# A change to a kernel

A Trainium2 kernel in raw Bass. Each change is traced through the code before it is run; then its result is given, and at the end why.

## The inputs

From the reference program:

~~~python
kernel_name = 'mk_gnn_ffn_d2_gnn_r32_84ba40'
~~~

The reference program's inputs, by name, type and shape:

~~~text
x: float32 [3125, 256]
src: int32 [50000]
dst: int32 [50000]
edge_attr_3: float32 [50000, 3]
edge_weight: float32 [50000]
L0_gnn_weight: float32 [256, 256]
L0_gnn_learnable_diag: float32 [256]
L0_gnn_bias: float32 [256]
L0_ffn_gate_w: float32 [256, 16]
L0_ffn_gate_b: float32 [16]
L0_ffn_w1: float32 [16, 256, 512]
L0_ffn_b1: float32 [16, 512]
L0_ffn_w2: float32 [16, 512, 256]
L0_ffn_b2: float32 [16, 256]
L0_ffn_gamma: float32 [256]
L0_ffn_beta: float32 [256]
L1_gnn_W: float32 [256, 256]
L1_gnn_a_src: float32 [8, 32]
L1_gnn_a_dst: float32 [8, 32]
L1_gnn_edge_W: float32 [256, 3]
L1_gnn_edge_b: float32 [256]
L1_gnn_bias: float32 [256]
L1_ffn_W1: float32 [256, 1024]
L1_ffn_b1: float32 [1024]
L1_ffn_Wg: float32 [1024, 8]
L1_ffn_bg: float32 [8]
L1_ffn_Wd: float32 [8, 1024, 256]
L1_ffn_bd: float32 [8, 256]
~~~

## The kernel

This version passes the check below. Parts that the changes do not touch are left out, as marked.

~~~python
import concourse.bass as bass
from concourse import mybir
from concourse.alu_op_type import AluOpType as ALU
from contextlib import ExitStack, contextmanager
F32 = mybir.dt.float32
I32 = mybir.dt.int32
BF16 = mybir.dt.bfloat16
ACT = mybir.ActivationFunctionType
AX = mybir.AxisListType.X
P = 128
N = 3125
C = 256
KC = C // P
NT = (N + P - 1) // P
NPAD = NT * P
E = 50000
EP, EJ = 125, 400
# ... lines 18 to 22 left out
E1, F1 = 8, 1024
FC0, FC1 = F0 // P, F1 // P
S0 = (2 * NPAD + E0 * (P - 1)) // P
S1 = (NPAD + E1 * (P - 1)) // P
# ... lines 27 to 29 left out
BG = 4
# ... lines 31 to 37 left out
        self.eng, self.sem, self.base, self.n = eng, sem, 0, 0
# ... lines 39 to 49 left out
class Pool_:
    def __init__(self, nc, ctx, tag):
        self.nc, self.ctx, self.tag = nc, ctx, tag
    def sb(self, name, shape, dt=F32):
        return self.ctx.enter_context(self.nc.sbuf_tensor(f"{self.tag}_{name}", shape, dt))
    def ps(self, name, shape, dt=F32):
        return self.ctx.enter_context(self.nc.psum_tensor(f"{self.tag}_{name}", shape, dt))
    def sem(self, name):
        sem = self.nc.alloc_semaphore(f"{self.tag}_{name}")
        self.ctx.callback(spent.append, sem)
        return sem
# ... lines 61 to 82 left out
        def _(pool):
            nc.gpsimd.iota(cst["iota"][:], pattern=[[1, P]], base=0, channel_multiplier=0,
                           allow_small_or_imprecise_dtypes=True).then_inc(s_pool, 1)
            nc.gpsimd.iota(ip[:], pattern=[[0, 1]], base=0, channel_multiplier=1,
                           allow_small_or_imprecise_dtypes=True).then_inc(s_pool, 1)
        @block.vector
        def _(dve):
            link = Chain(dve, s_chain)
            dve.wait_ge(s_pool, 2)
            link(nc.vector.tensor_scalar(cst["lower"][:], cst["iota"][:], ip[:, 0:1], None, ALU.is_gt))
            link(nc.vector.tensor_scalar(cst["ident"][:], cst["iota"][:], ip[:, 0:1], None, ALU.is_equal))
            link(nc.vector.tensor_copy(cst["identb"][:], cst["ident"][:]))
            link(nc.vector.memset(cst["ones"][:], 1.0))
# ... lines 96 to 122 left out
def plan_edges(nc, a, A, cst, ek, rec1, tab1, mtab, mask, seen, buckets, starts, gbs, ewz, x, s_x, mean, scale, unsorted, dump):
    K = NT
    count, before = a.sb("count", [P, 2, K]), a.sb("before", [P, K])
    src, dst, nxt = (a.sb(m, [P, EJ], I32) for m in ("src", "dst", "nxt"))
    ew, attr, part, down = a.sb("ew", [P, EJ]), a.sb("attr", [P, EJ, 3]), a.sb("part", [P, EJ], I32), a.sb("down", [P, EJ])
# ... lines 128 to 140 left out
        a.sem(m) for m in ("edge", "over", "act", "std", "wide", "row", "seen"))
    s_wn, s_bias, s_turned, s_enc, s_zero, s_split, s_out = (
        a.sem(m) for m in ("wn", "bias", "turned", "enc", "zero", "split", "out"))
    s_src, s_dst, s_in, s_next, s_falls, s_fell, s_clear, s_keys, s_of, s_pos, s_none = (
        a.sem(m) for m in ("src", "dst", "in", "next", "falls", "fell", "clear", "keys", "of", "pos", "none"))
    full = (NT - 1) * P
    with nc.Block() as block:
        @block.scalar
        def _(act):
            nc.scalar.dma_start(wn[:], A["L1_gnn_edge_W"].rearrange("(o p) c -> p o c", p=P)).then_inc(s_wn, 16)
            nc.scalar.dma_start(enc[3:4, :], A["L1_gnn_edge_b"].unsqueeze(0)).then_inc(s_bias, 16)
# ... lines 152 to 167 left out
            act.wait_ge(s_x, 32)
# ... lines 169 to 180 left out
        def _(pool):
            nc.gpsimd.memset(nxt[:], N).then_inc(s_clear, 1)
            nc.gpsimd.memset(x[:, NT - 1, :], 0.0).then_inc(s_clear, 1)
            nc.gpsimd.memset(rec1[:EP, :, 5], 1.0).then_inc(s_of, 1)
            nc.gpsimd.iota(dump[:].rearrange("p a q -> p (a q)"), pattern=[[P, 3 * BG * G]], base=DUMP, channel_multiplier=1,
                           allow_small_or_imprecise_dtypes=True).then_inc(s_none, 1)
            nc.gpsimd.iota(edge[:], pattern=[[-2, K]], base=1, channel_multiplier=0,
                           allow_small_or_imprecise_dtypes=True).then_inc(s_edge, 1)
            pool.wait_ge(s_edge, 1)
            nc.gpsimd.tensor_scalar(edge[:], edge[:], 0.5, None, ALU.mult).then_inc(s_edge, 1)
            nc.gpsimd.memset(eps[:], EPS).then_inc(s_edge, 1)
            nc.gpsimd.memset(ewz[:], 0.0).then_inc(s_zero, 1)
            nc.gpsimd.memset(fill[:], 0.0).then_inc(s_fill, 1)
            pool.wait_ge(s_fill, 1)
            nc.gpsimd.memset(fill[:, :, 1], -1.0).then_inc(s_fill, 1)
            nc.gpsimd.memset(zero[:], 0.0).then_inc(s_fill, 1)
        @block.vector
        def _(dve):
# ... lines 199 to 205 left out
            V.tensor_copy(of[1], part[:EP]).then_inc(s_keys, 1)
# ... lines 207 to 251 left out
        def _(pe):
            pe.wait_ge(s_wn, 16)
            for o in range(KC):
                last = nc.tensor.transpose(turned[0:3, o * P:(o + 1) * P], wn[:, o, :], cst["ident"][:])
            last.then_inc(s_turned, 1)
            pe.wait_ge(s_count, 1)
            nc.tensor.matmul(below_ps[:, 0:K], cst["lower"][:EP, :], count[:EP, 0, :], start=True, stop=True)
            nc.tensor.matmul(total_ps[0][:, 0:K], cst["ones"][:EP, :], count[:EP, 0, :], start=True, stop=True).then_inc(s_sums, 1)
            for k in range(K):
                pe.wait_ge(s_seen, k + 1)
                last = nc.tensor.matmul(pos_ps[:EP, 0:EJ], cst["ident"][:EP, 0:EP], seen[:EP, k, :],
                                        start=(k == 0), stop=(k == K - 1))
            last.then_inc(s_pos, 1)
            pe.wait_ge(s_falls, 1)
            pe.wait_ge(s_enc, 1)
            nc.tensor.matmul(turned[0:1, C:C + 1], cst["ones"][:EP, 0:1], falls[:EP], start=True, stop=True).then_inc(s_fell, 1)
            pe.wait_ge(s_count, 2)
            nc.tensor.matmul(total_ps[1][:, 0:K], cst["ones"][:EP, :], count[:EP, 1, :], start=True, stop=True).then_inc(s_sums, 1)
            for k in range(2):
                pe.wait_ge(s_wide, k + 1)
                for m in range(2):
                    last = nc.tensor.transpose(row_ps[k][:, m * P:m * P + NG], wide[k][0:NG, m, :], cst["ident"][0:NG, 0:NG])
                last.then_inc(s_row, 1)
        @block.sync
        def _(sp):
# ... lines 277 to 283 left out
            sp.dma_start(nxt[EP - 1:EP, 0:EJ - 1], A["dst"][last + 1:E].unsqueeze(0)).then_inc(s_next, 16)
            sp.dma_start(x[:, 0:NT - 1, :], A["x"][0:full].rearrange("(t p) c -> p t c", p=P)).then_inc(s_x, 16)
            sp.dma_start(x[0:N - full, NT - 1, :], A["x"][full:N]).then_inc(s_x, 16)
# ... lines 287 to 293 left out
            for q in range(G):
                for i in range(3):
                    at = q * 32 + i * PF
                    for j in range(3):
                        sp.dma_start(ewz[at + 3 * j:at + 3 * j + 3, q, :], encb[0:3, i, :]).then_inc(s_out, 16)
                    sp.dma_start(ewz[at + 9:at + 10, q, :], encb[3:4, i, :]).then_inc(s_out, 16)
# ... lines 300 to 303 left out
            sp.wait_ge(s_out, 16 * 12 * G)
def order_edges(nc, a, cst, rec, table, mask, seen, unsorted):
# ... lines 306 to 308 left out
    part, digit, pos = a.sb("part", [P, EJ], I32), a.sb("digit", [P, EJ]), a.sb("pos", [P, EJ], I32)
    before, count, total, base = (a.sb(m, [P, NT]) for m in ("before", "count", "total", "base"))
# ... lines 311 to 315 left out
    s_full, s_free = [a.sem(f"full{s}") for s in range(2)], [a.sem(f"free{s}") for s in range(2)]
    with nc.Block() as block:
        @block.vector
        def _(dve):
            with guarded(dve, only_if):
                link, V = Chain(dve, s_chain), nc.vector
                for d, (shift, K) in enumerate(digits):
# ... lines 323 to 351 left out
                    with dve.Fori(1, turns) as i:
                        for s2 in range(2):
                            dve.wait_ge(s_free[s2], i * (16 * B) + done)
                            V.tensor_copy(ix[s2][:EP], pos[:EP, bass.ds(i * (2 * B) + s2 * B, B)]).then_inc(s_full[s2], 1)
                            V.tensor_copy(rw[s2][:EP], rec[:EP, bass.ds(i * (2 * B) + s2 * B, B), :]).then_inc(s_full[s2], 1)
        @block.tensor
        def _(pe):
            with guarded(pe, only_if):
                for d, (shift, K) in enumerate(digits):
                    pe.wait_ge(s_count, d + 1)
                    nc.tensor.matmul(below_ps[:, 0:K], cst["lower"][:EP, :], count[:EP, 0:K], start=True, stop=True)
                    nc.tensor.matmul(total_ps[:, 0:K], cst["ones"][:EP, :], count[:EP, 0:K], start=True, stop=True).then_inc(s_sums, 1)
        @block.gpsimd
        def _(pool):
            with guarded(pool, only_if):
                for d in range(len(digits)):
                    with pool.Fori(0, turns) as i:
                        for s in range(2):
                            pool.wait_ge(s_full[s], (i + 1) * 2 + d * turns * 2)
                            pool.sem_inc(s_begin, 1)
                            for b in range(B):
                                nc.gpsimd.indirect_dma_start(
                                    table, bass.IndirectOffsetOnAxis(ap=ix[s][:EP, b:b + 1], axis=0),
                                    rw[s][:EP, b, :], None).then_inc(s_free[s], 16)
                    for s in range(2):
                        pool.wait_ge(s_free[s], (d + 1) * turns * 16 * B)
        @block.sync
        def _(sp):
            with guarded(sp, only_if):
                for d in range(len(digits)):
                    for s in range(2):
                        sp.wait_ge(s_free[s], (d + 1) * turns * 16 * B)
                    if d + 1 < len(digits):
                        sp.dma_start(rec[:EP], table[0:E].rearrange("(p j) r -> p j r", p=EP)).then_inc(s_back, 16)
                        sp.wait_ge(s_back, 16 * (d + 1))
def message_rows(nc, a, A, cst, n, tab1, starts, buckets, gbs, dump, mtab, etab, segtab, ix1, penn, wts, s_w1, s_wts,
                 x, mean, scale, agg):
    H8 = H
    RO, RL, ES, SR = 4, 7, 8, 3 * BG
    RS, late = RO + RL, E0 // 2
# ... lines 392 to 414 left out
        a.sem(m) for m in ("shift", "n", "agg", "here", "sum", "took", "bias"))
    s_rows = [a.sem(f"rows{s}") for s in range(RS)]
    s_tile, s_free = [a.sem(f"tile{s}") for s in range(8)], [a.sem(f"free{s}") for s in range(RS)]
    s_store, s_segst = [a.sem(f"store{s}") for s in range(ES)], [a.sem(f"segst{s}") for s in range(2)]
# ... lines 419 to 427 left out
    with nc.Block() as block:
        @block.sync
        def _(sp):
# ... lines 431 to 439 left out
            def store(g):
                sp.wait_ge(s_eth, g + 1)
                sp.dma_start(etab[g], et[g % ES][:]).then_inc(s_store[g % ES], 16)
# ... lines 443 to 446 left out
            def load_sums(g):
# ... lines 448 to 452 left out
                sp.dma_start(rw[g % RS][:].rearrange("p q r -> p (q r)"),
                             mtab[bass.ds(at, GE), :].rearrange("(p q) r -> p (q r)", p=P)).then_inc(s_rows[g % RS], 16)
            for g in range(9):
                load(g)
            for g in range(NG):
# ... lines 458 to 462 left out
                if g % 6 == 5 and g // 6 < late:
                    e = g // 6
                    sp.dma_start(wts["w1"][:, e], A["L0_ffn_w1"][e].rearrange("(k p) f -> p k f", p=P)).then_inc(s_w1, 16)
# ... lines 466 to 470 left out
            for e in range(late, E0):
                sp.dma_start(wts["w1"][:, e], A["L0_ffn_w1"][e].rearrange("(k p) f -> p k f", p=P)).then_inc(s_w1, 16)
            for k in range(ES):
                sp.wait_ge(s_store[k], 16 * ((NG - k + ES - 1) // ES))
# ... lines 475 to 477 left out
        def _(dve):
            link, V = Chain(dve, s_chain), nc.vector
            def records(t):
# ... lines 481 to 489 left out
                part, spare = low[:, 0:len(gs)], dump[:, t % 3 * BG:t % 3 * BG + len(gs)]
                link(V.tensor_tensor(part, pos, spare, ALU.subtract))
                link(V.tensor_tensor(part, part, real, ALU.mult))
                V.tensor_tensor(ix[:, gs[0]:gs[-1] + 1, :], part, spare, ALU.add).then_inc(s_ix, 1)
            def attributes(t):
# ... lines 495 to 506 left out
                part = low[:, 0:len(gs)]
                link(V.scalar_tensor_tensor(part, rows[:, at, :, 0], spot[:, 1:2], rows[:, at, :, 5], ALU.add, ALU.mult))
                link(V.tensor_scalar(ix1[:, gs[0]:gs[-1] + 1, :], part, spot[:, 0:1], None, ALU.add))
            def hots(g):
                if g >= ES:
                    dve.wait_ge(s_store[g % ES], 16 * (g // ES))
# ... lines 513 to 544 left out
            def take(g):
                b = dve.value_load(hgb[0:1, g:g + 1], min_val=0, max_val=NT - 1)
                to = agg[:, bass.ds(b, 1), :].rearrange("p a c -> p (a c)")
                dve.wait_ge(s_sum, g + 1)
                V.tensor_tensor(to, to, p_m[g % 2][:, 0, :], ALU.add).then_inc(s_took, 1)
# ... lines 550 to 588 left out
        def _(pe):
            T = nc.tensor
            def turn(g):
                t, k, to = g // BG, g % BG, p_hot[g % 2]
# ... lines 593 to 659 left out
        def _(act):
            S = nc.scalar
            def copy_turned(g):
# ... lines 663 to 666 left out
                if g >= ES:
                    act.wait_ge(s_store[g % ES], 16 * (g // ES))
# ... lines 669 to 718 left out
        def _(pool):
            nc.gpsimd.memset(agg[:], 0.0).then_inc(s_agg, 1)
            for g in range(NG):
                pool.wait_ge(s_ix, g // BG + 1)
                pool.wait_ge(s_id, g + 1)
                pool.wait_ge(s_rw, g + 1)
                pool.sem_inc(s_go, 1)
                for q in range(G):
                    nc.gpsimd.indirect_dma_start(
                        mtab, bass.IndirectOffsetOnAxis(ap=ix[:, g, q:q + 1], axis=0),
                        rw[g % RS][:, q, :], None).then_inc(s_free[g % RS], 16)
            landed(pool)
TB = 5
TURNS = NT // TB
# ... lines 733 to 737 left out
def row_broadcast(sp, to, vec, sem):
    sp.dma_start(to, vec.unsqueeze(0).broadcast_to([P] + list(vec.shape))).then_inc(sem, 16)
# ... lines 740 to 780 left out
def nodes0(nc, a, cst, wts, s_wts, x, n, agg, ntab, logits):
# ... lines 782 to 789 left out
    s_store = [a.sem(f"store{s}") for s in two]
    AHEAD, BEHIND = 2, 8
    with nc.Block() as block:
        @block.sync
        def _(sp):
            for c in range(TURNS):
                sp.wait_ge(s_n, (c + 1) * TB)
                sp.dma_start(ntab[c * TB * P:(c + 1) * TB * P].rearrange("(t p) c -> p t c", p=P),
                             nn[c % 2][:]).then_inc(s_store[c % 2], 16)
            for k in two:
                sp.wait_ge(s_store[k], 16 * ((TURNS - k + 1) // 2))
        @block.vector
        def _(dve):
# ... lines 803 to 813 left out
            def normalized(c):
                norm.scale(dve, link, V, c)
                if c >= 2:
                    dve.wait_ge(s_store[c % 2], 16 * (c // 2))
# ... lines 818 to 839 left out
            dve.wait_ge(s_took, TURNS)
# ... lines 841 to 888 left out
        def _(act):
            S = nc.scalar
            def copy_turned(i):
                act.wait_ge(s_t, i + 1)
                if i >= 2:
                    act.wait_ge(s_o, i - 1)
                S.copy(xt[i % 2][:], p_t[i % 2][:, 0:C]).then_inc(s_xt, 1)
            def copy_gate(i):
                act.wait_ge(s_g, i + 1)
                if i >= 2:
                    act.wait_ge(s_l, i - 1)
                S.copy(xg[i % 2][:], p_g[i % 2][:, 0:C]).then_inc(s_xg, 1)
            act.wait_ge(s_b, 1)
            S.copy(wts["b1t"][:].rearrange("p e f -> p (e f)"), p_b[:, 0:E0 * FC0]).then_inc(s_b1, 1)
            for i in range(NT + BEHIND):
                if i < NT:
                    copy_turned(i)
                if i % TB == 0 and 0 < i // TB <= TURNS:
                    norm.root(act, S, i // TB - 1)
                if 0 <= i - BEHIND + 1 < NT:
                    copy_gate(i - BEHIND + 1)
            act.wait_ge(s_b1, 1)
def gate(nc, tag, cst, logits, K, keys, weights):
    ranks = len(weights)
    with ExitStack() as ctx:
# ... lines 914 to 917 left out
        with nc.Block() as block:
            @block.vector
            def _(dve):
                link, V = Chain(dve, s_chain), nc.vector
                link(V.tensor_scalar(rev[:], cst["iota"][:, 0:K], -1.0, float(K), ALU.mult, ALU.add))
                for r in range(ranks):
                    key = keys[:, r * NT:(r + 1) * NT]
                    link(V.tensor_reduce(top[r][:], logits[:], AX, ALU.max))
                    link(V.tensor_tensor(eq[:], logits[:], bc(top[r][:], 2, K), ALU.is_equal))
# ... lines 927 to 929 left out
                    if r < ranks - 1:
                        link(V.tensor_tensor(eq[:], bc(cst["iota"][:, 0:K], 1, NT), bc(key, 2, K), ALU.is_equal))
                        link(V.scalar_tensor_tensor(logits[:], eq[:], -BIG, logits[:], ALU.mult, ALU.add))
# ... lines 933 to 938 left out
                else:
                    V.tensor_tensor(logits[:], logits[:], bc(top[0][:], 2, K), ALU.subtract).then_inc(s_arg, 1)
                    dve.wait_ge(s_exp, 1)
                    link(V.tensor_reduce(weights[0], logits[:], AX, ALU.add))
                    link(V.reciprocal(weights[0], weights[0]))
            @block.scalar
            def _(act):
                act.wait_ge(s_arg, 1)
                to = top[1] if ranks == 2 else logits
                nc.scalar.activation(to[:], to[:], ACT.Exp).then_inc(s_exp, 1)
def route(nc, a, cst, keys, ranks, K, S, experts, gather_at, scatter_at, first_load=None):
    J = ranks * NT
# ... lines 951 to 953 left out
    before, count, groups, ends, base = (a.sb(m, [P, K]) for m in ("before", "count", "groups", "ends", "base"))
    ti, posf, posi, part = a.sb("ti", [P, K], I32), a.sb("posf", [P, J]), a.sb("posi", [P, J], I32), a.sb("part", [P, J], I32)
# ... lines 956 to 958 left out
    JP = 5
# ... lines 960 to 964 left out
    with nc.Block() as block:
        @block.gpsimd
        def _(pool):
            nc.gpsimd.iota(column[:], pattern=[[1, J]], base=0, channel_multiplier=0,
                           allow_small_or_imprecise_dtypes=True).then_inc(s_pool, 1)
            nc.gpsimd.iota(spare[:], pattern=[[P, S]], base=ranks * NPAD, channel_multiplier=1,
                           allow_small_or_imprecise_dtypes=True).then_inc(s_pool, 1)
        @block.sync
        def _(sp):
            if first_load is not None:
                first_load(sp)
        @block.vector
        def _(dve):
            link, V = Chain(dve, s_chain), nc.vector
            link(V.tensor_tensor(mask[:], bc(keys[:], 1, K), bc(cst["iota"][:, 0:K], 2, J), ALU.is_equal))
# ... lines 980 to 997 left out
            link(V.tensor_scalar(part[:], posi[:], P - 1, None, ALU.bitwise_and))
            link(V.tensor_copy(lane[:], part[:]))
            link(V.tensor_scalar(part[:], posi[:], 7, None, ALU.arith_shift_right))
            link(V.tensor_copy(slot[:], part[:]))
            dve.wait_ge(s_pool, 2)
            for i in range(PARTS):
                js, to = slice(i * JP, (i + 1) * JP), code[i % 2]
                if i >= 2:
                    dve.wait_ge(s_code, i - 1)
                link(V.tensor_tensor(to[:, :, 0, :], bc(cst["iota"][:, 0:S], 1, JP), bc(slot[:, js], 2, S), ALU.is_equal))
                link(V.tensor_tensor(to[:, :, 1, :], to[:, :, 0, :], bc(column[:, js], 2, S), ALU.mult))
                link(V.tensor_scalar(to[:, :, 2, :], to[:, :, 0, :], cst["ip"][:, 0:1], None, ALU.mult))
# ... lines 1010 to 1012 left out
            link(V.tensor_scalar(experts, gbf[:], float(K - 1), None, ALU.min))
# ... lines 1014 to 1018 left out
            link(V.tensor_scalar(late[:], late[:], float(NT), -float(NPAD), ALU.is_ge, ALU.mult))
            link(V.tensor_tensor(gather_at, at[:], late[:], ALU.add))
            link(V.tensor_tensor(at[:], at[:], spare[:], ALU.subtract))
            link(V.tensor_tensor(at[:], at[:], of[:, 0, :], ALU.mult))
            link(V.tensor_tensor(scatter_at, at[:], spare[:], ALU.add))
        @block.tensor
        def _(pe):
            pe.wait_ge(s_count, 1)
            nc.tensor.matmul(below_ps[:, 0:K], cst["lower"][:], count[:], start=True, stop=True)
            nc.tensor.matmul(total_ps[:, 0:K], cst["ones"][:], count[:], start=True, stop=True).then_inc(s_sums, 1)
            for i in range(PARTS):
                pe.wait_ge(s_hot, i + 1)
                for j in range(JP):
                    last = nc.tensor.matmul(p_code[:, 0:3 * S], hot[i % 2][:, j, :], code[i % 2][:, j].rearrange("p k s -> p (k s)"),
# ... lines 1033 to 1040 stand in the diff
    xt, ht = [a.sb(f"xt{s}", [P, C]) for s in two], [a.sb(f"ht{s}", [P, FC, P]) for s in two]
    turned, y = [a.ps(f"turned{s}", [P, 512]) for s in two], [a.ps(f"y{s}", [P, 512]) for s in two]
    hidden = [a.ps(f"hidden{s}", [P, HB * 512]) for s in two]
    s_turned, s_xt, s_hidden, s_ht, s_y, s_ys, s_go, s_own1, s_bias, s_own2 = (
        a.sem(m) for m in ("turned", "xt", "hidden", "ht", "y", "ys", "go", "own1", "bias", "own2"))
    s_rows, s_out = ([a.sem(f"{m}{s}") for s in slots] for m in ("rows", "out"))
    fixed = len(w1.shape) == 3
# ... lines 1048 to 1053 stand in the diff
            def gather(t):
                if t >= RS:
                    pool.wait_ge(s_turned, t - RS + 1)
                    pool.sem_inc(s_go, 1)
# ... lines 1058 to 1074 stand in the diff
            for s in slots:
                pool.wait_ge(s_out[s], 16 * ((tiles - s + RS - 1) // RS))
        @block.vector
        def _(dve):
            V = nc.vector
            def expert(t):
                return dve.value_load(experts[0:1, t:t + 1], min_val=0, max_val=count - 1)
            def first_weights(t, e):
                if t:
                    dve.wait_ge(s_hidden, t)
                V.tensor_copy(own1[:], w1[:, bass.ds(e, 1)].rearrange("p a k f -> p (a k) f")).then_inc(s_own1, 1)
                if t >= 2:
                    dve.wait_ge(s_ht, t - 1)
                V.tensor_copy(bias[t % 2][:], b1t[:, bass.ds(e, 1), :].rearrange("p a f -> p (a f)")).then_inc(s_bias, 1)
            def second_weights(t, e):
                if t:
                    dve.wait_ge(s_y, t)
                V.tensor_copy(own2[:], w2[:, bass.ds(e, 1)].rearrange("p a f c -> p (a f) c")).then_inc(s_own2, 1)
            def emit(t, e):
# ... lines 1094 to 1101 stand in the diff
            if not fixed:
                first_weights(0, e[0])
            second_weights(0, e[0])
            if not fixed:
                first_weights(1, e[1])
            for t in range(tiles):
                if t + 2 < tiles:
                    e.append(expert(t + 2))
                    if not fixed:
                        first_weights(t + 2, e[2])
                if t + 1 < tiles:
# ... lines 1113 to 1115 left out
        def _(pe):
# ... lines 1117 to 1135 left out
            def second_products(t):
                pe.wait_ge(s_ht, t + 1)
                pe.wait_ge(s_own2, t + 1)
                if t >= 2:
                    pe.wait_ge(s_ys, t - 1)
# ... lines 1141 to 1143 left out
            for sem, value in ready:
# ... lines 1145 to 1148 left out
            for t in range(tiles):
                if t + 1 < tiles:
                    first_products(t + 1)
                if t + 2 < tiles:
# ... lines 1153 to 1155 left out
        def _(act):
            S = nc.scalar
            def copy_rows(t):
                act.wait_ge(s_turned, t + 1)
                if t >= 2:
                    act.wait_ge(s_hidden, t - 1)
                S.copy(xt[t % 2][:], turned[t % 2][:, 0:C]).then_inc(s_xt, 1)
            def units(t):
                act.wait_ge(s_hidden, t + 1)
                if not fixed:
                    act.wait_ge(s_bias, t + 1)
                if t >= 2:
                    act.wait_ge(s_y, t - 1)
                for f in range(FC):
                    last = S.activation(ht[t % 2][:, f, :], hidden[t % 2][:, f * P:(f + 1) * P], func,
                                        bias=bias[t % 2][:, f:f + 1])
                last.then_inc(s_ht, 1)
            copy_rows(0)
            copy_rows(1)
            for t in range(tiles):
                units(t)
                if t + 2 < tiles:
                    copy_rows(t + 2)
def nodes1(nc, a, cst, A, wts, s_wts, x, n_table, ytable, wt, hparts, hdram, acc):
    two = range(2)
    LASTC = (TURNS - 1) * TB
    got = [[a.sb(f"got{r}{c}", [P, TB, C])[:] for c in range(TURNS)] for r in two]
    got.append([acc[:, c * TB:(c + 1) * TB, 0:C] for c in range(TURNS)])
# ... lines 1184 to 1196 left out
    s_got, s_out = [a.sem(f"got{c}") for c in range(TURNS)], [a.sem(f"out{s}") for s in range(4)]
# ... lines 1198 to 1202 left out
    with nc.Block() as block:
        @block.sync
        def _(sp):
            def load(c):
                at = slice(c * TB * P, (c + 1) * TB * P)
                for r, of in enumerate((ytable[0:NPAD], ytable[NPAD:2 * NPAD], n_table)):
                    sp.dma_start(got[r][c], of[at].rearrange("(t p) c -> p t c", p=P)).then_inc(s_got[c], 16)
            def store(i):
                sp.wait_ge(s_row, i + 1)
                sp.dma_start(hdram[i * P:(i + 1) * P], row[i % 4][:, H:HP]).then_inc(s_out[i % 4], 16)
            load(0)
            row_broadcast(sp, av[:, 0, :], A["L1_gnn_a_src"].rearrange("h d -> (h d)"), s_av)
            row_broadcast(sp, av[:, 1, :], A["L1_gnn_a_dst"].rearrange("h d -> (h d)"), s_av)
            row_broadcast(sp, bi[:], A["L1_gnn_bias"], s_bi)
            for c in range(1, TURNS):
                load(c)
            sp.wait_ge(s_none, 1)
            sp.dma_start(hdram[ZROW:ZROW + P], none[:]).then_inc(s_zero, 16)
            for i in range(NT):
                store(i)
            sp.wait_ge(s_zero, 16)
            for k in range(4):
                sp.wait_ge(s_out[k], 16 * ((NT - k + 3) // 4))
        @block.vector
        def _(dve):
            link, V = Chain(dve, s_chain), nc.vector
            def combine(c):
                dve.wait_ge(s_got[c], 48)
                for b in range(TB):
                    i = c * TB + b
                    to = got[2][c][:, b, :]
# ... lines 1234 to 1237 left out
            def update(c):
                norm.scale(dve, link, V, c)
                dve.wait_ge(s_be, c + 1)
                for b in range(TB):
                    i = c * TB + b
                    to = got[2][c][:, b, :]
# ... lines 1244 to 1306 left out
        def _(act):
# ... lines 1308 to 1321 left out
            def take(i):
                act.wait_ge(s_o, i + 1)
                if i >= 4:
                    act.wait_ge(s_out[i % 4], 16 * (i // 4))
# ... lines 1326 to 1340 left out
            for c in range(TURNS):
                if c + 2 < TURNS:
# ... lines 1343 to 1357 left out
                if c + 1 < TURNS:
# ... lines 1359 to 1362 left out
        def _(pool):
# ... lines 1364 to 1381 left out
            for c in range(TURNS):
# ... lines 1383 to 1395 left out
            pool.wait_ge(s_sum, TURNS)
            pool.wait_ge(s_be, TURNS)
            pool.wait_ge(s_acc, TURNS)
def ffn0(nc, cst, A, wts, s_w1, x, ntab, logits, wt):
    ytab = nc.dram_tensor("ytab0", (2 * NPAD + S0 * P, C), F32, kind="Internal").ap()
    with ExitStack() as c1:
        b = Pool_(nc, c1, "ffn0x")
        w2, b2b = b.sb("w2", [P, E0, FC0, C]), b.sb("b2b", [P, E0, C])
        experts, gather_at, scatter_at = b.sb("experts", [1, S0], I32), b.sb("gat", [P, S0], I32), b.sb("sat", [P, S0], I32)
        s_w2 = b.sem("w2")
        def load(sp):
            for e in range(E0):
                sp.dma_start(w2[:, e], A["L0_ffn_w2"][e].rearrange("(k p) c -> p k c", p=P)).then_inc(s_w2, 16)
            row_broadcast(sp, b2b[:], A["L0_ffn_b2"], s_w2)
        with ExitStack() as c2:
            keys = Pool_(nc, c2, "ffn0k").sb("keys", [P, 2 * NT])
            gate(nc, "gate0", cst, logits, E0, keys, [w[:] for w in wt])
            route(nc, Pool_(nc, c2, "route0"), cst, keys, 2, E0, S0, experts[:], gather_at[:], scatter_at[:], load)
        with ExitStack() as c2:
            run_experts(nc, Pool_(nc, c2, "exp0"), cst, S0, E0, experts, gather_at, scatter_at, ntab, wts["w1"][:], wts["b1t"],
# ... lines 1416 to 1462 stand in the diff
    flat, wg, bg = a.sb("flat", [FC1, P]), a.sb("wg", [P, FC1, E1]), a.sb("bg", [P, E1])
    xt, ht = [a.sb(f"xt{s}", [P, KC, CT * P]) for s in two], [a.sb(f"ht{s}", [P, CT * P]) for s in two]
    flip = [a.sb(f"flip{s}", [E1, CT * P]) for s in two]
    p_t = [a.ps(f"p_t{s}", [P, 512]) for s in two]
    p_h = [a.ps(f"p_h{s}", [P, 512]) for s in range(HS)]
    p_g, p_l = a.ps("p_g", [P, 512]), a.ps("p_l", [P, 512])
    norm = Norm(a, "norm", CT)
    s_chain, s_in, s_b1, s_bt, s_n, s_t, s_xt, s_h, s_ht, s_g, s_flip, s_l = (a.sem(m) for m in (
        "chain", "in", "b1", "bt", "n", "t", "xt", "h", "ht", "g", "flip", "l"))
    s_store = a.sem("store")
    def tiles(c):
        return range(c * CT, min(c * CT + CT, NT))
    def wide(c):
        return len(tiles(c)) * P
    with nc.Block() as block:
        @block.sync
        def _(sp):
            sp.dma_start(flat[:], A["L1_ffn_b1"].rearrange("(f p) -> f p", p=P)).then_inc(s_in, 16)
            sp.dma_start(w1[:], A["L1_ffn_W1"].rearrange("(k p) f -> p k f", p=P)).then_inc(s_in, 16)
            sp.dma_start(wg[:], A["L1_ffn_Wg"].rearrange("(k p) e -> p k e", p=P)).then_inc(s_in, 16)
            row_broadcast(sp, bg[:], A["L1_ffn_bg"], s_in)
            for e in range(E1):
                sp.dma_start(w2[:, e], A["L1_ffn_Wd"][e].rearrange("(k p) c -> p k c", p=P)).then_inc(s_w2, 16)
            row_broadcast(sp, b2b[:], A["L1_ffn_bd"], s_w2)
            for c in range(CTURNS):
# ... lines 1488 to 1494 stand in the diff
            sums = acc[:].rearrange("p t (h d) -> p t h d", d=D + 1)
            def nodes(c):
                for i in tiles(c):
                    to = part[i % 2]
                    link(V.tensor_tensor(to[:].rearrange("p (h d) -> p h d", d=D), sums[:, i, :, 0:D],
                                         bc(den[:, i, :], 2, D), ALU.mult))
                    link(V.tensor_tensor(x[:, i, :], x[:, i, :], to[:], ALU.add))
                    norm.stats(link, V, i, x[:, i, :])
                norm.variance(link, V, c)
            def normalized(c):
                norm.scale(dve, link, V, c)
                for i in tiles(c):
# ... lines 1507 to 1510 left out
            for c in range(CTURNS):
                if c + 1 < CTURNS:
# ... lines 1513 to 1515 left out
            dve.wait_ge(s_l, CTURNS)
            link(V.tensor_tensor(logits[:], p_l[:, 0:NT * E1].rearrange("p (t e) -> p t e", e=E1), bc(bg[:], 1, NT), ALU.add))
        @block.tensor
        def _(pe):
# ... lines 1520 to 1527 left out
            def hidden(j):
                c, f = j // FC1, j % FC1
                pe.wait_ge(s_xt, tiles(c)[-1] + 1)
                if j >= HS:
                    pe.wait_ge(s_ht, j - HS + 1)
                for k in range(KC):
                    last = T.matmul(p_h[j % HS][:, 0:wide(c)], w1[:, k, f * P:(f + 1) * P], xt[c % 2][:, k, 0:wide(c)],
                                    start=(k == 0), stop=(k == KC - 1))
                last.then_inc(s_h, 1)
            def gates(j):
                c, f = j // FC1, j % FC1
# ... lines 1539 to 1541 left out
                T.matmul(p_g[0:E1, 0:wide(c)], wg[:, f, :], ht[j % 2][:, 0:wide(c)], start=(f == 0),
                         stop=(f == FC1 - 1)).then_inc(s_g, 1)
            def back(c):
                pe.wait_ge(s_flip, c + 1)
                for b, i in enumerate(tiles(c)):
                    last = T.transpose(p_l[:, i * E1:(i + 1) * E1], flip[c % 2][:, b * P:(b + 1) * P],
                                       cst["ident"][0:E1, 0:E1])
                last.then_inc(s_l, 1)
            pe.wait_ge(s_in, 64)
            T.transpose(p_l[:, 0:FC1], flat[:], cst["ident"][0:FC1, 0:FC1]).then_inc(s_b1, 1)
            for i in tiles(0):
                turn(i)
            for j in range(CTURNS * FC1):
                c, f = j // FC1, j % FC1
                hidden(j)
                if c + 1 < CTURNS and f >= 3 and f - 3 < len(tiles(c + 1)):
                    turn(tiles(c + 1)[f - 3])
# ... lines 1559 to 1562 left out
            gates(CTURNS * FC1 - 1)
            back(CTURNS - 1)
        @block.scalar
        def _(act):
            S = nc.scalar
            def copy_turned(i):
                c, b = i // CT, i % CT
                act.wait_ge(s_t, i + 1)
                if c >= 2 and b == 0:
                    act.wait_ge(s_h, (c - 1) * FC1)
                S.copy(xt[c % 2][:, :, b * P:(b + 1) * P], p_t[i % 2][:, 0:C].rearrange("p (k m) -> p k m", k=KC)).then_inc(s_xt, 1)
            def units(j):
                c, f = j // FC1, j % FC1
# ... lines 1576 to 1578 left out
                S.activation(ht[j % 2][:, 0:wide(c)], p_h[j % HS][:, 0:wide(c)], ACT.Gelu, bias=b1t[:, 0, f:f + 1]).then_inc(s_ht, 1)
            def flips(c):
                act.wait_ge(s_g, (c + 1) * FC1)
                if c >= 2:
                    act.wait_ge(s_l, c - 1)
                S.copy(flip[c % 2][:, 0:wide(c)], p_g[0:E1, 0:wide(c)]).then_inc(s_flip, 1)
            act.wait_ge(s_b1, 1)
            S.copy(b1t[:, 0, :], p_l[:, 0:FC1]).then_inc(s_bt, 1)
# ... lines 1587 to 1589 left out
            for i in tiles(0):
                copy_turned(i)
            for j in range(CTURNS * FC1):
                c, f = j // FC1, j % FC1
# ... lines 1594 to 1596 left out
                if f == 1 and c + 2 < CTURNS:
                    norm.root(act, S, c + 2)
                if c + 1 < CTURNS and f >= 3 and f - 3 < len(tiles(c + 1)):
                    copy_turned(tiles(c + 1)[f - 3])
# ... lines 1601 to 1607 left out
def attention(nc, a, cst, etab, segtab, ewz, ix1, penn, gb, keep, hparts, hdram, acc, spare):
    RS, SE = 12, 10
# ... lines 1610 to 1644 left out
    with nc.Block() as block:
        @block.sync
        def _(sp):
            for g in range(NG):
                t = g // BG
                if g % BG == 0:
                    w = len(groups(t)) * G * H
                    if t >= 2:
                        sp.wait_ge(s_rb, t - 1)
                    sp.dma_start(seg[t % 2][0:w], segtab[t, 0:w]).then_inc(s_seg[t % 2], 16)
                if g >= SE:
                    sp.wait_ge(s_wide, g - SE + 1)
                    sp.wait_ge(s_edge, (g - SE) // BG + 1)
                sp.dma_start(hz[g % SE][:], etab[g]).then_inc(s_hz[g % SE], 16)
        @block.gpsimd
        def _(pool):
            for g in range(NG):
                if g >= RS:
                    pool.wait_ge(s_msg, g - RS + 1)
                if g >= 3:
                    pool.wait_ge(s_prod, g - 2)
                    pool.sem_inc(s_go, 1)
                for q in range(G):
                    nc.gpsimd.indirect_dma_start(
                        rows[:, g % RS, q, :], None, hdram,
                        bass.IndirectOffsetOnAxis(ap=ix1[:, g, q:q + 1], axis=0)).then_inc(s_rows[g % RS], 16)
# ... lines 1671 to 1750 left out
        def _(act):
# ... lines 1752 to 1757 left out
            def own_tile(g):
# ... lines 1759 to 1761 left out
                S.copy(node[g % 2][:].rearrange("p k c -> p (k c)"),
                       hparts[:, bass.ds(b, 1), :, :].rearrange("p a k c -> p (a k c)")).then_inc(s_node, 1)
            def weights(g):
# ... lines 1765 to 1769 left out
                S.copy(msg[g % 2][:].rearrange("p q (h d) -> p q h d", d=D + 1)[:, :, :, D:D + 1],
                       ex[t % 2][:, j * G:(j + 1) * G, :].unsqueeze(3)).then_inc(s_weight, 1)
# ... lines 1772 to 1783 left out
            def keep_total(g):
# ... lines 1785 to 1788 left out
                S.copy(acc[:, bass.ds(b, 1), :].rearrange("p a c -> p (a c)"), total[g % 2][:]).then_inc(s_kept, 1)
# ... lines 1790 to 1817 left out
        def _(dve):
# ... lines 1819 to 1837 left out
            def alphas(t):
                gs = groups(t)
                w, at = len(gs) * G, slice(gs[0] % RS, gs[0] % RS + len(gs))
                to = al[t % 2][:, 0:w]
# ... lines 1842 to 1847 left out
                V.scalar_tensor_tensor(to, to, 0.2, to, ALU.mult, ALU.max).then_inc(s_al, 1)
# ... lines 1849 to 1880 left out
            def gathered(g):
                t, j = g // BG, g % BG
                last, to = total[(g + 1) % 2], total[g % 2]
                if g >= 2:
                    dve.wait_ge(s_kept, g - 1)
                if j == 0:
                    dve.wait_ge(s_fall, t + 1)
                    link(V.tensor_tensor(to[:].rearrange("p (h d) -> p h d", d=D + 1),
                                         last[:].rearrange("p (h d) -> p h d", d=D + 1), bc(fall[t % 2][:], 2, D + 1), ALU.mult))
                    dve.wait_ge(s_acc, g + 1)
                    V.tensor_tensor(to[:], to[:], p_acc[g % 2][:, 0:HW], ALU.add).then_inc(s_add, 1)
                else:
                    dve.wait_ge(s_acc, g + 1)
                    V.scalar_tensor_tensor(to[:], last[:], keep[:, g:g + 1], p_acc[g % 2][:, 0:HW], ALU.mult,
# ... lines 1895 to 1915 left out
def build(nc, A, out):
    spent.clear()
    with ExitStack() as ctx:
        top = Pool_(nc, ctx, "top")
        cst = {n: top.sb(n, [P, P]) for n in ("iota", "lower", "ident", "ones")}
        cst["identb"], cst["ip"] = top.sb("identb", [P, P], BF16), top.sb("ip", [P, 1])
        with ExitStack() as c1:
            constants(nc, Pool_(nc, c1, "const"), cst)
# ... lines 1924 to 1926 left out
        s_x = top.sem("x_in")
        tab1 = nc.dram_tensor("tab1", (E + GE, 8), F32, kind="Internal").ap()
        mtab = nc.dram_tensor("mtab", (DUMP + 3 * BG * GE, RW), F32, kind="Internal").ap()
        ntab = nc.dram_tensor("ntab", (NPAD, C), F32, kind="Internal").ap()
        hdram = nc.dram_tensor("hdram", (NPAD + P, HR), F32, kind="Internal").ap()
        etab = nc.dram_tensor("etab", (NG, P, ET), BF16, kind="Internal").ap()
        segtab = nc.dram_tensor("segtab", (NB, P, 2, P), BF16, kind="Internal").ap()
        x = top.sb("x", [P, NT, C])
        with ExitStack() as cx:
            b = Pool_(nc, cx, "plan")
# ... lines 1937 to 1940 left out
            with ExitStack() as c2:
                a = Pool_(nc, c2, "edges")
# ... lines 1943 to 1945 left out
                with ExitStack() as c3:
                    plan_edges(nc, Pool_(nc, c3, "place"), A, cst, ek, rec1, tab1, mtab, mask, seen, buckets, starts, gb, ewz, x, s_x, mean, scale,
                               unsorted, dump)
                with ExitStack() as c3:
                    order_edges(nc, Pool_(nc, c3, "order"), cst, rec1, tab1, mask, seen, unsorted)
            w = Pool_(nc, cx, "wts")
            wts = {m: w.sb(m, shape) for m, shape in (
                ("b1t", [P, E0, FC0]), ("ga", [P, C]), ("be", [P, C]), ("wn", [P, KC, C]))}
            s_w1, s_wts = w.sem("w1"), w.sem("small")
            logits, wt = w.sb("logits", [P, NT, E0]), [w.sb(f"wt{r}", [P, NT]) for r in range(2)]
            with ExitStack() as ce:
                wts["w1"] = Pool_(nc, ce, "first").sb("w1", [P, E0, KC, F0])
                with ExitStack() as cn:
                    n0 = Pool_(nc, cn, "nodes0")
# ... lines 1960 to 1963 left out
                    with ExitStack() as c2:
                        agg = Pool_(nc, c2, "agg").sb("agg", [P, NT, C])
                        with ExitStack() as c3:
                            message_rows(nc, Pool_(nc, c3, "msgs"), A, cst, n, tab1, starts, buckets, gb, dump, mtab,
                                         etab, segtab, ix1, penn, wts, s_w1, s_wts, x, mean, scale, agg)
                        reuse_semaphores(nc)
                        nodes0(nc, Pool_(nc, c2, "upd0"), cst, wts, s_wts, x, n, agg, ntab, logits)
                ytab = ffn0(nc, cst, A, wts, s_w1, x, ntab, logits, wt)
            reuse_semaphores(nc)
            acc = Pool_(nc, cx, "sum").sb("acc", [P, NT, HW])
            with ExitStack() as c0:
                hparts = Pool_(nc, c0, "heads").sb("parts", [P, NT, 3, HN], BF16)
                with ExitStack() as c1:
                    nodes1(nc, Pool_(nc, c1, "upd1"), cst, A, wts, s_wts, x, ntab, ytab, wt, hparts, hdram, acc)
                with ExitStack() as c1:
                    attention(nc, Pool_(nc, c1, "att"), cst, etab, segtab, ewz, ix1, penn, gb[1], buckets[1], hparts, hdram, acc,
                              [wts["wn"][:].rearrange("p k c -> p (k c)"), logits[:].rearrange("p t e -> p (t e)")])
            reuse_semaphores(nc)
# ... lines 1982 to 1988 stand in the diff
            ffn1(nc, cst, x, ntab, out, front)
_INS = ['x', 'src', 'dst', 'edge_attr_3', 'edge_weight', 'L0_gnn_weight', 'L0_gnn_learnable_diag', 'L0_gnn_bias',
        'L0_ffn_gate_w', 'L0_ffn_gate_b', 'L0_ffn_w1', 'L0_ffn_b1', 'L0_ffn_w2', 'L0_ffn_b2', 'L0_ffn_gamma',
        'L0_ffn_beta', 'L1_gnn_W', 'L1_gnn_a_src', 'L1_gnn_a_dst', 'L1_gnn_edge_W', 'L1_gnn_edge_b', 'L1_gnn_bias',
        'L1_ffn_W1', 'L1_ffn_b1', 'L1_ffn_Wg', 'L1_ffn_bg', 'L1_ffn_Wd', 'L1_ffn_bd']
_OUT = ((N, C), 'float32')
def kernel(**inputs):
    import numpy as np
    import concourse.bacc as bacc
# ... lines 1998 to 2000 left out
    for name in _INS:
        a = np.ascontiguousarray(inputs[name])
        arrays[f"in_{name}"] = a
        args[name] = nc.dram_tensor(f"in_{name}", a.shape, mybir.dt.from_np(a.dtype), kind="ExternalInput").ap()
    out = nc.dram_tensor("out_dram", _OUT[0], F32, kind="ExternalOutput").ap()
# ... lines 2006 to 2008 left out
~~~

## The check

Each version is built for the chip and then run in the instruction-level simulator with its race detector on. The run must end, and the outputs must be finite and agree with the reference within bounds. A version can fail by a data race, a semaphore race, a deadlock, NaN or inf, wrong values, a read of memory that it has not written, or a refusal by the build. The simulator fills memory that was never written with NaN and refuses most reads of bytes that still belong to an earlier tile.

## Change 1, to the kernel above

~~~diff
--- before.py
+++ after.py
@@ -1033,8 +1033,8 @@
                                             start=(i == 0 and j == 0), stop=(i == PARTS - 1 and j == JP - 1))
                 last.then_inc(s_code, 1)
 def run_experts(nc, a, cst, tiles, count, experts, gather_at, scatter_at, rows_table, w1, b1t, FC, w2, b2, func, ytable,
-                ready):
-    RS = 3
+                ready, old=None, s_old=None):
+    RS, XS = 3, 5
     two, slots = range(2), range(RS)
     HB = (FC * P + 511) // 512
     rows, ys = [a.sb(f"rows{s}", [P, C]) for s in slots], [a.sb(f"ys{s}", [P, C]) for s in slots]
@@ -1048,6 +1048,9 @@
     own1 = w1 if fixed else a.sb("own1", [P, KC, FC * P])
     bias = [b1t[:, 0, :]] * 2 if fixed else [a.sb(f"bias{s}", [P, FC]) for s in two]
     own2 = a.sb("own2", [P, FC, C])
+    if old is not None:
+        xw, part = [a.sb(f"xw{s}", [P, C + 1]) for s in range(XS)], a.sb("part", [P, C])
+        s_xw, s_part = [a.sem(f"xw{s}") for s in range(XS)], a.sem("part")
     with nc.Block() as block:
         @block.gpsimd
         def _(pool):
@@ -1058,17 +1061,33 @@
                 nc.gpsimd.indirect_dma_start(
                     rows[t % RS][:], None, rows_table,
                     bass.IndirectOffsetOnAxis(ap=gather_at[:, t:t + 1], axis=0)).then_inc(s_rows[t % RS], 16)
+            def gather_old(t):
+                if t == 0:
+                    pool.wait_ge(s_old, 16)
+                if t >= XS:
+                    pool.wait_ge(s_ys, t - XS + 1)
+                nc.gpsimd.indirect_dma_start(
+                    xw[t % XS][:], None, old,
+                    bass.IndirectOffsetOnAxis(ap=gather_at[:, t:t + 1], axis=0)).then_inc(s_xw[t % XS], 16)
             def scatter(t):
                 pool.wait_ge(s_ys, t + 1)
                 pool.sem_inc(s_go, 1)
-                nc.gpsimd.indirect_dma_start(
-                    ytable, bass.IndirectOffsetOnAxis(ap=scatter_at[:, t:t + 1], axis=0),
-                    ys[t % RS][:], None).then_inc(s_out[t % RS], 16)
+                to = bass.IndirectOffsetOnAxis(ap=scatter_at[:, t:t + 1], axis=0)
+                if old is None:
+                    nc.gpsimd.indirect_dma_start(ytable, to, ys[t % RS][:], None).then_inc(s_out[t % RS], 16)
+                else:
+                    nc.gpsimd.indirect_dma_start(ytable, to, ys[t % RS][:], None, bounds_check=N - 1,
+                                                 oob_is_err=False).then_inc(s_out[t % RS], 16)
             for t in range(RS):
                 gather(t)
+            if old is not None:
+                for t in range(2):
+                    gather_old(t)
             for t in range(tiles):
                 if t + RS < tiles:
                     gather(t + RS)
+                if old is not None and t + 2 < tiles:
+                    gather_old(t + 2)
                 if t:
                     scatter(t - 1)
             scatter(tiles - 1)
@@ -1094,8 +1113,17 @@
                 dve.wait_ge(s_y, t + 1)
                 if t >= RS:
                     dve.wait_ge(s_out[t % RS], 16 * (t // RS))
-                V.tensor_tensor(ys[t % RS][:], y[t % 2][:, 0:C], b2[:, bass.ds(e, 1), :].rearrange("p a c -> p (a c)"),
-                                ALU.add).then_inc(s_ys, 1)
+                bias2 = b2[:, bass.ds(e, 1), :].rearrange("p a c -> p (a c)")
+                if old is None:
+                    V.tensor_tensor(ys[t % RS][:], y[t % 2][:, 0:C], bias2, ALU.add).then_inc(s_ys, 1)
+                else:
+                    if t:
+                        dve.wait_ge(s_ys, t)
+                    V.tensor_tensor(part[:], y[t % 2][:, 0:C], bias2, ALU.add).then_inc(s_part, 1)
+                    dve.wait_ge(s_part, t + 1)
+                    dve.wait_ge(s_xw[t % XS], 16 * (t // XS + 1))
+                    V.scalar_tensor_tensor(ys[t % RS][:], part[:], xw[t % XS][:, C:C + 1], xw[t % XS][:, 0:C], ALU.mult,
+                                           ALU.add).then_inc(s_ys, 1)
             for sem, value in ready:
                 dve.wait_ge(sem, value)
             e = [expert(0), expert(1)]
@@ -1416,47 +1444,25 @@
                         FC0, w2, b2b, ACT.Relu, ytab, ((s_w1, 16 * E0), (s_w2, 16 * (E0 + 1))))
     return ytab
 def ffn1(nc, cst, x, ntab, out, front):
-    ytab = nc.dram_tensor("ytab1", (NPAD + S1 * P, C), F32, kind="Internal").ap()
-    wt, w1, w2, b1t, b2b, logits, s_w2 = (front[m] for m in ("wt", "w1", "w2", "b1t", "b2b", "logits", "s_w2"))
+    wt, w1, w2, b1t, b2b, logits, s_w2, old = (front[m] for m in ("wt", "w1", "w2", "b1t", "b2b", "logits", "s_w2", "old"))
     with ExitStack() as c1:
         k = Pool_(nc, c1, "ffn1k")
         keys = k.sb("keys", [P, NT])
         experts, gather_at, scatter_at = k.sb("experts", [1, S1], I32), k.sb("gat", [P, S1], I32), k.sb("sat", [P, S1], I32)
+        s_old = k.sem("old")
+        def keep_weights(sp):
+            sp.dma_start(old[:, C:C + 1].rearrange("(t p) c -> p t c", p=P), wt[:].unsqueeze(2),
+                         allow_slow_non_contiguous=True).then_inc(s_old, 16)
         gate(nc, "gate1", cst, logits, E1, keys, [wt[:]])
         with ExitStack() as c2:
-            route(nc, Pool_(nc, c2, "route1"), cst, keys, 1, E1, S1, experts[:], gather_at[:], scatter_at[:])
+            route(nc, Pool_(nc, c2, "route1"), cst, keys, 1, E1, S1, experts[:], gather_at[:], scatter_at[:], keep_weights)
         with ExitStack() as c2:
             run_experts(nc, Pool_(nc, c2, "exp1"), cst, S1, E1, experts, gather_at, scatter_at, ntab, w1[:], b1t,
-                        FC1, w2, b2b, ACT.Gelu, ytab, ((s_w2, 16 * (E1 + 1)),))
-    with ExitStack() as c1:
-        finish(nc, Pool_(nc, c1, "ffn1c"), x, ytab, wt, out)
-def finish(nc, a, x, ytab, wt, out):
-    got = [a.sb(f"got{s}", [P, TB, C]) for s in range(TURNS)]
-    s_got, s_x, s_out = [a.sem(f"got{c}") for c in range(TURNS)], a.sem("x"), a.sem("out")
-    full = (NT - 1) * P
-    with nc.Block() as block:
-        @block.sync
-        def _(sp):
-            for c in range(TURNS):
-                sp.dma_start(got[c][:], ytab[c * TB * P:(c + 1) * TB * P].rearrange("(t p) c -> p t c", p=P)).then_inc(s_got[c], 16)
-            for c in range(TURNS):
-                sp.wait_ge(s_x, (c + 1) * TB)
-                lo, hi = c * TB, min((c + 1) * TB, NT - 1)
-                sp.dma_start(out[lo * P:hi * P].rearrange("(t p) c -> p t c", p=P), x[:, lo:hi, :]).then_inc(s_out, 16)
-            sp.dma_start(out[full:N], x[0:N - full, NT - 1, :]).then_inc(s_out, 16)
-            sp.wait_ge(s_out, 16 * (TURNS + 1))
-        @block.vector
-        def _(dve):
-            V = nc.vector
-            for i in range(NT):
-                c, b = i // TB, i % TB
-                if b == 0:
-                    dve.wait_ge(s_got[c], 16)
-                V.scalar_tensor_tensor(x[:, i, :], got[c][:, b, :], wt[:, i:i + 1], x[:, i, :], ALU.mult, ALU.add).then_inc(s_x, 1)
+                        FC1, w2, b2b, ACT.Gelu, out, ((s_w2, 16 * (E1 + 1)),), old, s_old)
 CT = 4
 CTURNS = (NT + CT - 1) // CT
 def hidden1(nc, a, cst, A, x, acc, n, ntab, front):
-    w1, w2, b1t, b2b, logits, s_w2 = (front[m] for m in ("w1", "w2", "b1t", "b2b", "logits", "s_w2"))
+    w1, w2, b1t, b2b, logits, s_w2, old = (front[m] for m in ("w1", "w2", "b1t", "b2b", "logits", "s_w2", "old"))
     two = range(2)
     HS = 4
     den, part = a.sb("den", [P, NT, H]), [a.sb(f"part{s}", [P, C]) for s in two]
@@ -1488,7 +1494,8 @@
                 lo, hi = tiles(c)[0], tiles(c)[-1] + 1
                 sp.wait_ge(s_n, hi)
                 sp.dma_start(ntab[lo * P:hi * P].rearrange("(t p) c -> p t c", p=P), n[:, lo:hi, :]).then_inc(s_store, 16)
-            sp.wait_ge(s_store, 16 * CTURNS)
+                sp.dma_start(old[lo * P:hi * P, 0:C].rearrange("(t p) c -> p t c", p=P), x[:, lo:hi, :]).then_inc(s_store, 16)
+            sp.wait_ge(s_store, 32 * CTURNS)
         @block.vector
         def _(dve):
             link, V = Chain(dve, s_chain), nc.vector
@@ -1982,7 +1989,7 @@
             f = Pool_(nc, cx, "ffn1")
             front = dict(wt=f.sb("wt", [P, NT]), w1=f.sb("w1", [P, KC, F1]), w2=f.sb("w2", [P, E1, FC1, C]),
                          b1t=f.sb("b1t", [P, 1, FC1]), b2b=f.sb("b2b", [P, E1, C]), logits=f.sb("logits", [P, NT, E1]),
-                         s_w2=f.sem("w2"))
+                         s_w2=f.sem("w2"), old=nc.dram_tensor("xwtab", (NPAD, C + 1), F32, kind="Internal").ap())
             with ExitStack() as c0:
                 n = Pool_(nc, c0, "nodes1").sb("n", [P, NT, C])
                 hidden1(nc, Pool_(nc, c0, "hid1"), cst, A, x, acc, n, ntab, front)
~~~

### Trace

1. Inventory.
 - `run_experts`: gains `old=None, s_old=None` and `XS = 5`; new SBUF tensors `xw` (five of [P, 257]) and `part` ([P, 256]); new semaphores `s_xw[0..4]` and `s_part`.
 - Pool: new `gather_old`; `scatter` gains `bounds_check=N - 1, oob_is_err=False` when `old` is given; two early calls and one call per trip.
 - `emit`: two DVE instructions in place of one, through `part`.
 - `ffn1`: `ytab1` and `finish` go; new `keep_weights`, `s_old`; the table scattered into is `out`.
 - `hidden1`: a second store per turn, into `old[..., 0:C]`; final wait 32 * `CTURNS`.
 - `build`: DRAM tensor `xwtab` of (3200, 257).

2. Who writes `old` before it is gathered? Columns 0..255 come from `sp.dma_start(old[lo * P:hi * P, 0:C]..., x[:, lo:hi, :])`. With CT = 4 and NT = 25, CTURNS = 7. Turn 0 covers rows 0..511, turn 3 rows 1536..2047, turn 6 only tile 24, rows 3072..3199. All 3200 rows are covered, the 75 padding rows included, and `x[:, NT - 1, :]` had been zeroed on every partition. Column 256 comes from `keep_weights`, from `wt` as [P, 25, 1]; row t*128+p receives `wt[p, t]`. Every byte of all 257 columns has a writer.

3. Is `x` final when it is stored? The store follows `sp.wait_ge(s_n, hi)`, and `nodes(c)` updates `x` through `link` before the normalisation that leads to `n`. The increments of `s_n` lie in unprinted lines, but the same wait already guards the `n` store, and `n` derives from `x` of that turn. No printed later write to `x` exists in this phase. The new store adds 16 per turn: two per turn over 7 turns gives 224 = 32 * 7, met only when all fourteen DMAs have landed. No intermediate wait on this semaphore is printed that the doubled rate could satisfy early.

4. Is the weight column ordered with the first gather? `gate` writes `wt` by `link(V.reciprocal(...))` and its block ends; the load runs in the following `route` block. The block end separates the two. The completion is `.then_inc(s_old, 16)`, and `gather_old(0)` does `pool.wait_ge(s_old, 16)`. One DMA feeds that semaphore, so the full 16 means landed, as the Trainium skill's DMA page states. Later gathers follow on the same sequencer. The `s_old` semaphore belongs to `k`, which outlives `run_experts`. The DMA has 3200 four-byte runs, 200 per engine over 16 engines, far below that page's 65,535 limit; it is slow, not illegal.

5. Slot reuse of `xw`. Tiles: S1 = (3200 + 8*127)//128 = 4216//128 = 32.
 - t = 0..4: slots 0..4, no reuse wait.
 - t = 5: slot 0, waits `s_ys` >= 1, raised by the instruction that last read slot 0 for tile 0.
 - t = 17: slot 2, waits `s_ys` >= 13, raised after tile 12, slot 2.
 - t = 31: slot 1, waits `s_ys` >= 27, raised after tile 26, slot 1.
 The consumer waits `16 * (t // XS + 1)`: tile 0 waits 16, tile 17 waits 64, tile 31 waits 112. Slot 1 holds tiles 1, 6, ..., 31, seven loads, 112. Can two loads of one slot be in flight and mix counts? No: the next load waits on the consumer, which waited for the former full count.

6. Can Pool and DVE block each other? Pool issues gathers 0..2, then old gathers 0 and 1. Trip 0: `gather(3)`, which needs `s_turned` >= 1, then `gather_old(2)`, no scatter. Trip 1: `gather(4)`, `gather_old(3)`, `scatter(0)` waiting `s_ys` >= 1; DVE's tile 0 needs only `xw[0]`, already issued. Middle trip 15: `gather_old(17)` needs `s_ys` >= 13, while `scatter(13)` in trip 14 already required 14. Trip 29 issues `gather_old(31)`; trips 30 and 31 issue none; the last scatter is tile 31. Tile t's old row is always issued two trips ahead, so `emit(t)` never needs a scatter that waits on itself. No cycle.

7. `emit`, neighbours on DVE. For t = 0: `part` written, `s_part` 1, wait 1, wait `s_xw[0]` 16, then the product into `ys[0]`, `s_ys` 1. For t = 1: wait `s_ys` >= 1 before `part` is overwritten; last: wait 31, `s_part` 32. The read-after-write through `part` has a completion wait, which the Trainium skill's Vector page requires since the drain is no fence. PSUM `y` is read by the first instruction; PE's `second_products(t)` waits `s_ys` >= t - 1, raised later than that read. `ys` reuse keeps its `s_out` wait, before both writes.

8. Operands. `tensor_tensor` has one PSUM input, legal. `scalar_tensor_tensor` takes two SBUF tensors starting at partition 0 and a [P, 1] fp32 scalar, the operand order of the deleted `finish`. The result is (y + b2) * weight + x, equal to the deleted formula row by row, since the same `gather_at` picks `ntab` and `old`.

9. Scatter into `out`. Real nodes have rows 0..3124 once each (one rank). Padding nodes have 3125..3199, and empty slots take `spare` from base 3200. Could either land outside `out` (3125 rows)? `bounds_check=N - 1` makes 3124 the last admitted row, and `oob_is_err=False` skips the rest. Does skipping leave an unwritten row? No: each of 3125 rows has its own routed slot. Two scatters in flight name disjoint admitted rows. Whether the count still reaches 16 with skipped rows is the behaviour of that form; the Trainium skill says that SWDGE has all 16 engines post whatever the shape.

10. Does `gather_at` stay inside 3200? Empty slots carry a zero code, and the printed correction subtracts 3200 only for tiles at or above 25; the remaining lines are unprinted, but `ntab` of 3200 rows already accepts the same index.

11. The missing `sem_inc(s_go, 1)` in `gather_old`: does it drop an order? The wait itself precedes the DMA on Pool; by step 6 the `s_ys` wait was already passed at an earlier scatter. Nothing is lost in order.

12. Resources. `finish` removed five `s_got`, `s_x`, `s_out`: seven semaphores; five `s_xw`, `s_part`, `s_old` add seven. SBUF grows by 5*1028 + 1024 = 6164 bytes in a phase after the 25,600-byte `n` is released. The waits lost with `finish` guarded its own loads and stores; `out` is now covered by `pool.wait_ge(s_out[s], ...)`: slots receive 11, 11, 10 scatters, matching (32 - s + 2)//3.

13. Forecast: no fault is reached. The riskiest access is the indirect scatter into the 3125-row `out`, closed by `bounds_check=N - 1, oob_is_err=False`; the remaining doubt is the build's treatment of that form and of the slow column DMA.

Verdict before the run: it passes the check (chance of passing: 82 in 100).

### Result

The version passed the check. It also gave the right result on a Trainium2 chip.

## Why change 1 passed

A near version failed with a data race:

~~~text
RaceCondition: Single-core race (core 0)
WRITE(exp1_part) without proper synchronization with prior op READ(exp1_part) which is DVE instruction #3235, but this WRITE is only synchronized with DVE instructions through #3234.
[cut]
~~~

From that version to this one:

~~~diff
--- before.py
+++ after.py
@@ -1118,4 +1118,6 @@
                     V.tensor_tensor(ys[t % RS][:], y[t % 2][:, 0:C], bias2, ALU.add).then_inc(s_ys, 1)
                 else:
+                    if t:
+                        dve.wait_ge(s_ys, t)
                     V.tensor_tensor(part[:], y[t % 2][:, 0:C], bias2, ALU.add).then_inc(s_part, 1)
                     dve.wait_ge(s_part, t + 1)
~~~

The weakest place is the single buffer `part`, which every tile reuses while `ys` has three slots and `xw` five. In `emit`, `V.scalar_tensor_tensor(ys[t % RS][:], part[:], ...)` reads `part` and raises `s_ys`; the next tile's `V.tensor_tensor(part[:], ...)` overwrites it.

The new `if t: dve.wait_ge(s_ys, t)` keeps this right: tile 1 waits for 1 and tile 31 for 31, values that only the reads of tiles 0 and 30 raise.

The near version lacks exactly those two lines. Its message names the pair: a WRITE of `exp1_part` against READ #3235, with synchronization only through #3234. #3234 is likely the write of `part` that `dve.wait_ge(s_part, t + 1)` covers.

No other wait closes this. `s_y` comes from PE, whose `second_products(t)` waits only for `s_ys` t - 1, so it covers the read of tile t - 2. `s_out[t % RS]` reaches back to tile t - 3.

The rule is the message's: between these two DVE instructions, the write needs synchronization with the earlier read even on one engine. The Vector page says a drain precedes a next op, but adds that a next op that is not held starts earlier, and demonstrates staleness only for read-after-write. Whether the near version would go wrong on a chip is not run; this version was right on one.

The trace in hindsight. Step 7 decided it: it names the wait "before `part` is overwritten" and gives 1 and 31, as the code does. Step 13 ranked the scatter into `out` as riskiest, whereas the near version broke at `part`.

Step 1's "one call per trip" is false: `t + 2 < tiles` holds in trips 0 to 29 of 32, as step 6 itself finds. Step 6's "always issued two trips ahead" is false for tiles 0 and 1, which are issued before the loop.

Steps 3, 9 and 10 rest partly on left-out lines: the `s_n` increments and the slot codes. The pass settles for this run that the build accepts the bounded scatter and the slow column DMA, and that skipped rows do not stop the count.

To carry over. When one vector instruction is split in two through a single scratch buffer, check that the next trip's write waits for the previous trip's read, as well as that the read waits for its own write; waits that reach back two or three tiles do not cover it.
